# A change to a kernel

A Trainium2 kernel in raw Bass. Each change is traced through the code before it is run; then its result is given, and at the end why.

## The inputs

From the reference program:

~~~python
kernel_name = 'mk_conv_seq_d2_conv_nhwc128_r2_6e53fd'
~~~

The reference program's inputs, by name, type and shape:

~~~text
x: float32 [1, 256, 256, 64]
L0_conv_mask: float32 [1, 256, 256]
L0_conv_ln_w: float32 [64]
L0_conv_ln_b: float32 [64]
L0_conv_W_ap: float32 [64, 64]
L0_conv_b_ap: float32 [64]
L0_conv_W_ag: float32 [64, 64]
L0_conv_b_ag: float32 [64]
L0_conv_W_bp: float32 [64, 64]
L0_conv_b_bp: float32 [64]
L0_conv_W_bg: float32 [64, 64]
L0_conv_b_bg: float32 [64]
L0_conv_W_z: float32 [64, 64]
L0_conv_b_z: float32 [64]
L1_conv_ln1_w: float32 [64]
L1_conv_ln1_b: float32 [64]
L1_conv_left1: float32 [64, 64]
L1_conv_left2: float32 [64, 64]
L1_conv_right1: float32 [64, 64]
L1_conv_right2: float32 [64, 64]
L1_conv_ln2_w: float32 [64]
L1_conv_ln2_b: float32 [64]
L1_conv_out_w: float32 [64, 64]
L1_conv_gate: float32 [64, 64]
~~~

## The kernel

This version passes the check below. Parts that the changes do not touch are left out, as marked.

~~~python
from contextlib import ExitStack
import concourse.bass as bass
from concourse import mybir
F32 = mybir.dt.float32
BF16 = mybir.dt.bfloat16
ALU = mybir.AluOpType
ACT = mybir.ActivationFunctionType
P = 128
C = 64
N = 256
HALVES = N // P
EPS = 1e-5
ROOT_C = C ** 0.5
GUESS = float(0x5f375a86 - (1 << 30) - (1 << 22))
ROOT_FACTOR = 1.5 * ROOT_C
I32 = mybir.dt.int32
COLS = 8
STEPS = P // COLS
GRP = 16
GROUPS = P // GRP
CHUNKS = HALVES * GROUPS
CG = 8
GROUPS_C = C // CG
RING = 4
START = 4
def after(n):
    return START + 1 + n
QUADRANTS = [("z", 0, 0), ("z", 1, 0), ("z", 0, 1), ("z", 1, 1),
             ("x", 0, 0), ("x", 1, 0), ("x", 1, 1), ("x", 0, 1),
             ("p", 1, 1), ("p", 1, 0), ("p", 0, 0), ("p", 0, 1)]
X_BASE, P_BASE, LAST_BASE, M_END = 4 * STEPS, 8 * STEPS, 11 * STEPS, 12 * STEPS
def step(m):
    kind, rh, ch = QUADRANTS[m // STEPS]
    return kind, rh, ch, COLS * (m % STEPS)
def chunk_of(k):
    gens = [(0, "rhs", "col", 0), (0, "lhs", "row", 0), (0, "lhs", "row", 1), (0, "rhs", "col", 1)]
    if k < 4 * CHUNKS:
        layer, op, kind, half = gens[k // CHUNKS]
        i = k % CHUNKS
    elif k < 6 * CHUNKS:
        layer, op, kind, half = 1, ("lhs", "rhs")[k % 2], "row", 1
        i = (k - 4 * CHUNKS) // 2
    else:
        layer, op, kind, half = 1, ("rhs", "lhs")[k // CHUNKS - 6], "row", 0
        i = k % CHUNKS
    return layer, op, kind, half, i % GROUPS, i // GROUPS
DIRECT = CHUNKS
K_END = 8 * CHUNKS
LOAD_OF = {}
# ... lines 50 to 56 left out
FIRST_OF = {}
LAST_OF = {_k: _k for _k in range(DIRECT)}
# ... lines 59 to 61 left out
NEEDS = [2 * CHUNKS, 3 * CHUNKS, 4 * CHUNKS, 4 * CHUNKS, 6 * CHUNKS, 7 * CHUNKS, 8 * CHUNKS, 8 * CHUNKS]
RESTORED = {3: "lhs", 7: "rhs"}
UNITS = 2 * GROUPS_C
Z_LAGS = dict(load=-2, stats=0, centre=1, norm=2, high=2, low=3, turn_x=3, xt=4,
              col=4, store=5, project=4, gates=5, make=6)
X_LAGS = dict(turn=0, turn_out=0, mix=1, load=1, add=2, keep=3, stats=3, centre=5,
              norm=5, high=5, low=6, turn_x=7, xt=7, store=8, project=0, gates=0, make=1)
P_LAGS = dict(stats=-3, centre=-1, norm=0, turn=0, turn_out=1, mix=1, spread=-2,
              gate=0, gate_out=2, scale=2, load=2, residual=3, store=4, gate_load=-4, project=0, gates=1, make=1)
LATE_Z_LAGS = dict(Z_LAGS, turn_x=4, xt=5, col=5, store=6)
LAGS = {
    "z": Z_LAGS,
    "last z": LATE_Z_LAGS,
    "z in contraction": LATE_Z_LAGS,
    "second half": dict(LATE_Z_LAGS, project=0, gates=0, make=1, load=-4),
    "x with chunks": X_LAGS,
    "x alone": dict(X_LAGS, load=0, add=1, keep=2, stats=2, centre=4, norm=4, high=4,
                    low=5, turn_x=6, xt=6, store=7),
    "x every other tick": dict(X_LAGS, stats=4, centre=8, norm=8, high=8, low=9,
                               turn_x=10, xt=10, store=11),
    "p with chunks": P_LAGS,
    "p in contraction": dict(P_LAGS, gate_out=1, spread=-1, gate_load=-4),
    "p alone": dict(P_LAGS, gate_out=1, spread=-1, gate_load=-4),
}
def schedule():
    ticks = []
    def tick(phase, m=None, halves=(), unit=None, spill=None):
        ticks.append((phase, m, tuple(halves), unit, spill))
    def contraction(q, steps={}, spills={}):
        for u in range(UNITS):
            tick("z in contraction", steps.get(u), unit=(q, u), spill=spills.get(u))
# ... lines 93 to 101 left out
        tick("x with chunks", X_BASE + n, [64 + 2 * n, 65 + 2 * n])
    contraction(1)
    for n in range(STEPS):
        tick("x with chunks", X_BASE + STEPS + n, [96 + 2 * n, 97 + 2 * n])
    contraction(2)
    for n in range(STEPS):
        tick("x alone", X_BASE + 2 * STEPS + n)
    contraction(3)
    for n in range(2 * STEPS):
        tick("x every other tick", X_BASE + 3 * STEPS + n // 2 if n % 2 == 0 else None,
             [128 + 2 * n, 129 + 2 * n], spill=(1, 0, (n - 20) // 3) if n in (20, 23, 26, 29) else None)
    contraction(4, {}, {2 * n: (1, 1, n) for n in range(4)})
    for n in range(STEPS):
        tick("p with chunks", P_BASE + n, [192 + 2 * n, 193 + 2 * n])
# ... lines 116 to 128 left out
Z_LATE = 56
OTHERS_AT = 7
TICKS = schedule()
T_END = len(TICKS)
def due_stages():
    steps, halves, of_half = {}, {}, {}
    for t, (phase, m, hs, _, _) in enumerate(TICKS):
        for stage, lag in LAGS.get(phase, {}).items():
            if stage in ("project", "gates", "make"):
                for h in hs:
                    halves.setdefault((stage, t + lag), []).append(h)
                    of_half[(stage, h)] = t + lag
            elif m is not None:
                steps.setdefault((stage, t + lag), []).append(m)
                of_half[(stage, "step", m)] = t + lag
    return steps, halves, of_half
DUE_STEPS, DUE_HALVES, TICK_OF = due_stages()
def due(stage, t, kinds="zxp"):
    return [m for m in DUE_STEPS.get((stage, t), []) if step(m)[0] in kinds]
def due_halves(stage, t):
    return DUE_HALVES.get((stage, t), [])
def unit_at(t):
    return TICKS[t][3] if 0 <= t < T_END else None
MASK_FIRST, FIRST_MASKS = 22, 3 * C // 4
def first_masks_at(t):
    return range(max(0, t - MASK_FIRST), min(FIRST_MASKS, t - MASK_FIRST + 1))
VECTOR_MASKS = {0: ("lhs", 1, 2), 1: ("lhs", 0, 2), 2: ("rhs", 0, 2)}
EARLY = range(DIRECT + GROUPS, DIRECT + GROUPS + 6)
def ring_before(n):
    return n - 8 if n in (DIRECT + 14, DIRECT + 15) else n - 2
def ring_uses(n):
    return (n - DIRECT) // 2 + 1 - (3 if n >= DIRECT + 14 else 0)
def load_tick(n):
    layer, _, kind, half, group, other = chunk_of(FIRST_OF[n])
    last = 2 * STEPS + STEPS - 1 if n in EARLY else 0
    if kind == "row":
        last = STEPS * (QUADRANTS.index(("z" if layer == 0 else "x", half, other)) + 1) - 1
    else:
        last = X_BASE - 1
    stored = TICK_OF[("store", "step", last)]
    if n in EARLY:
        return stored + (n - EARLY[0]) // 2
    free = TICK_OF[("project", 2 * LAST_OF[ring_before(n)] + 1)]
    return max(stored, free)
LOADS_AT = {}
for _n in sorted(FIRST_OF):
    LOADS_AT.setdefault(load_tick(_n), []).append(_n)
def count_groups():
    groups, before = 0, {}
    for _, _, halves, unit, _ in TICKS:
        for h in halves:
            before[h] = groups
        if unit and unit[1] % 2:
            groups += 1
    return before
GROUPS_BEFORE = count_groups()
def first_after_contraction(h):
    return GROUPS_BEFORE[h] != GROUPS_BEFORE.get(h - 2, 0)
def centre_on_pool(m):
    return m < P_BASE
def triangle_layers(nc, x, mask, ln_w, ln_b, W_ap, b_ap, W_ag, b_ag, W_bp, b_bp, W_bg, b_bg,
# ... lines 190 to 192 left out
    xt_dram = [nc.dram_tensor(f"xt{n}", [HALVES, P, GROUPS, N, GRP], BF16).ap() for n in range(2)]
    xcol_dram = nc.dram_tensor("xcol", [HALVES, P, P, P], BF16).ap()
    x1_dram = nc.dram_tensor("x1", [N, N, C], F32).ap()
    spill_dram = [nc.dram_tensor(f"spill{n}", [P, HALVES, C, P], F32).ap() for n in range(2)]
    with ExitStack() as ctx:
        def sb(name, shape, dt=F32):
            return ctx.enter_context(nc.sbuf_tensor(name, shape, dt))
        def sem(name):
            return ctx.enter_context(nc.semaphore(name))
        operand = {"lhs": sb("lhs", [P, HALVES, C, P]), "rhs": sb("rhs", [P, HALVES, C, P])}
        quad = sb("quad", [P, P, C])
        last_quad = operand["lhs"][:, 0].rearrange("p c j -> p (c j)").rearrange(
            "p (g j c) -> p j g c", g=GROUPS_C, c=CG)
        chunk = sb("chunk", [P, 2, P * GRP], BF16)
        sig = sb("sig", [P, 2, C, COLS])
        masks = sb("masks", [P, 2, HALVES, N])
        mask_kj, mask_ki = masks[:, 0], masks[:, 1]
        xin = sb("xin", [P, RING, COLS, C])
        xc = sb("xc", [P, 2, COLS, C])
        split = sb("split", [P, 2, COLS, 2, C], BF16)
        gt = split[:, :, :, :, :].bitcast(F32).rearrange("p b t a c -> p b t (a c)")
        xt = sb("xt", [P, 2, GROUPS, GRP, GRP], BF16)
# ... lines 215 to 218 left out
        stats = sb("stats", [P, 4, COLS, 3])
        rstd = sb("rstd", [P, 2, 2, COLS])
        minus_var, guess, term = (sb(name, [P, 2, COLS]) for name in ("minus_var", "guess", "term"))
        ident = sb("ident", [P, P])
        ident_b = sb("ident_b", [P, P], BF16)
        ones_b = sb("ones_b", [P, P], BF16)
        w_lhs = [sb(f"w_lhs{n}", [P, 2, 2 * C], BF16) for n in range(2)]
        w_rhs = [sb(f"w_rhs{n}", [P, 2, 2 * C], BF16) for n in range(2)]
        w_gate = sb("w_gate", [P, 2, C], BF16)
        w_out = [sb(f"w_out{n}", [P, P]) for n in range(2)]
        bz_rows = sb("bz_rows", [P, C], BF16)
        ln2 = sb("ln2", [P, 2])
        banks = [ctx.enter_context(nc.psum_tensor(f"bank{n}", [P, 2, 512], F32)) for n in range(2)]
        ps_t = ctx.enter_context(nc.psum_tensor("ps_t", [P, COLS // 2, P], F32))
        ps_w = ctx.enter_context(nc.psum_tensor("ps_w", [P, COLS, C], F32))
        ps_x = ctx.enter_context(nc.psum_tensor("ps_x", [P, 2, COLS, P], BF16))
        ps_g = [ps_x[:, n].bitcast(F32).rearrange("p t c -> p (t c)").rearrange(
# ... lines 236 to 245 left out
        gchunk_landed = [sem(f"gchunk_landed{n}") for n in range(2)]
        gate_spread = sem("gate_spread")
        xt_stored = [sem(f"xt_stored{n}") for n in range(2)]
        col_done = sem("col_done")
        col_stored = [sem(f"col_stored{n}") for n in range(4)]
        spilled = [[sem(f"spilled{n}{kh}") for kh in range(HALVES)] for n in range(2)]
        restored = [sem(f"restored{n}") for n in range(2)]
        stats_done, newton, rooted = sem("stats_done"), sem("newton"), sem("rooted")
        centred_v, centred_p = sem("centred_v"), sem("centred_p")
        normed_v, normed_p, high_done, low_done = sem("normed_v"), sem("normed_p"), sem("high_done"), sem("low_done")
        x_turned, xt_done = sem("x_turned"), sem("xt_done")
        projected, gated, made = sem("projected"), sem("gated"), sem("made")
        masked_p, masked_v = sem("masked_p"), sem("masked_v")
        contracted, quad_done = sem("contracted"), sem("quad_done")
        turned, turned_out = sem("turned"), sem("turned_out")
# ... lines 261 to 263 left out
        def centred_by(m):
            return (centred_p, after(m)) if m < P_BASE else (centred_v, after(m - P_BASE))
        def normed_by(m):
            return (normed_v, after(m)) if m < X_BASE else (normed_p, after(m - X_BASE))
        def roots_of(pair):
            if OTHERS_AT + 5 <= 2 * pair < X_BASE:
                return ps_w[:, pair % 2, 0:2 * COLS].rearrange("p (s t) -> p s t", s=2)
            return rstd[:, pair % 2]
        def root_of(m):
            return roots_of(m // 2)[:, m % 2]
        scratch = quad[:, :, :].rearrange("p j c -> p (j c)")
        at = [0]
        def temp(rows, width):
            at[0] += width
            assert at[0] <= 6144
            return scratch[0:rows, at[0] - width:at[0]]
        staged = [scratch[:, 6144 + 512 * n:6144 + 512 * (n + 1)].bitcast(BF16) for n in range(4)]
        sig_staged = [sig[:, n].rearrange("p c t -> p (c t)").bitcast(BF16) for n in range(2)]
        SIG_STAGED = Z_LATE
        def col_buffer(m):
            if m < 2 * STEPS:
                return chunk[:, (m // 2) % 2, P * COLS * (m % 2):P * COLS * (m % 2 + 1)]
            if m < SIG_STAGED:
                return staged[m % 4]
            return sig_staged[m % 2]
# ... lines 289 to 306 left out
        PAIRED = X_BASE + 2 * STEPS + 1
        opair_2 = masks[:, 0].rearrange("p h n -> p (h n)").rearrange("p (n k) -> p n k", k=P)
        def opair_of(m):
            return opair_2 if PAIRED <= m < P_BASE and m % 2 else opair[:, :, :]
        def pairs_of_buffers(m):
            return 2 if PAIRED <= m < P_BASE else 1
        def gchunk_of(w):
            return gchunk if w < CHUNKS else chunk[:, w % 2]
        def column(v):
            return v.rearrange("(c a) -> c a", a=1)
        def row(v):
            return v.rearrange("(a c) -> a c", a=1)
        def set_loads(n):
            dst, wg, wv, bg, bv, layer = sets[n]
            todo = [(raw[n][:, 0:C], wg)]
            if wv is not None:
                todo.append((raw[n][:, C:2 * C], wv))
            if bg is not None:
                todo += [(bias_row[n][:, 0:C], row(bg)), (bias_row[n][:, C:2 * C], row(bv))]
            return todo
        def norm_loads(n):
            w, b = ((ln_w, ln_b), (ln1_w, ln1_b))[n]
            return [(norm_w[n], column(w)), (norm_b[n], column(b))]
        FIRST_SET, OTHER_SETS = 1, (0, 2, 3, 4)
# ... lines 331 to 333 left out
        act_loads = set_loads(2) + set_loads(3) + set_loads(4)
        for n, v in enumerate((ln2_w, ln2_b)):
            act_loads += [(ln2[h * C:(h + 1) * C, n:n + 1], column(v)) for h in range(2)]
        act_loads.append((bz, row(b_z).broadcast_to([P, C])))
        loads_diag = [(w_out[n][h * C:(h + 1) * C, h * C:(h + 1) * C], w)
                      for n, w in enumerate((W_z, out_w)) for h in range(2)]
        FIRST_LOADED = 16 * len(first_loads)
        LOADED = 16 * (len(loads) + len(act_loads) + len(loads_diag))
        def by_group(columns):
            return columns.rearrange("p (g j r) -> p j g r", g=GROUPS, r=GRP)
        def by_vector(columns):
            return columns.rearrange("p (j g r) -> p j g r", g=GROUPS, r=GRP)
        block = ctx.enter_context(nc.Block())
        @block.sync
        def _(sp):
            for s in x_stored:
                sp.sem_inc(s, 16)
            def load_x(m):
                kind, rh, ch, c0 = step(m)
                sp.wait_ge(*centred_by(m - RING))
                if m - RING >= X_BASE:
                    sp.wait_ge(x_stored[m % RING], 16 * ((m - RING - X_BASE) // RING + 2))
                if m == P_BASE:
                    for n in range(RING):
                        sp.wait_ge(x_stored[n], 16 * (4 * STEPS // RING + 1))
                src = x1_dram if kind == "p" else x3
                sp.dma_start(xin[:, m % RING], src[rh * P:(rh + 1) * P, ch * P + c0:ch * P + c0 + COLS, :]
                             ).then_inc(x_landed[m % RING], 16)
# ... lines 362 to 382 left out
            def load_gate(m):
                _, rh, ch, c0 = step(m)
                w = (m - P_BASE) // 2
                if w == 0:
                    for b in range(2):
                        sp.wait_ge(xt_stored[b], 16 * 32)
                if w == CHUNKS:
                    sp.wait_ge(projected, after(2 * K_END - 1))
                sp.wait_ge(gate_spread, after(w - 1 if w < CHUNKS else w - 2))
                sp.dma_start(gchunk_of(w).rearrange("p (g j r) -> p g j r", g=GROUPS, r=GRP),
                             xt_dram[1][rh, :, :, ch * P + c0:ch * P + c0 + GRP, :]
                             ).then_inc(gchunk_landed[w % 2], 16)
            def store_x(m):
                _, rh, ch, c0 = step(m)
                sp.wait_ge(added, after(m - X_BASE))
                sp.dma_start(x1_dram[rh * P:(rh + 1) * P, ch * P + c0:ch * P + c0 + COLS, :],
                             xin[:, m % RING]).then_inc(x_stored[m % RING], 16)
            def store_xt(m):
                kind, rh, ch, c0 = step(m)
                pair = m // 2
                sp.wait_ge(xt_done, after(m))
                sp.dma_start(xt_dram[kind == "x"][rh, :, :, ch * P + c0 - COLS:ch * P + c0 + COLS, :],
                             xt[:, pair % 2]).then_inc(xt_stored[pair % 2], 16)
            def store_cols(m):
                _, rh, _, c0 = step(m)
                sp.wait_ge(col_done, after(m))
                sp.dma_start(xcol_dram[rh, :, c0:c0 + COLS, :],
                             col_buffer(m).rearrange("p (j r) -> p j r", r=P)
                             ).then_inc(col_stored[m % 4], 16)
            def store_out(m):
                _, rh, ch, c0 = step(m)
                sp.wait_ge(summed, after(m - P_BASE))
                sp.dma_start(out3[rh * P:(rh + 1) * P, ch * P + c0:ch * P + c0 + COLS, :],
                             xin[:, m % RING]).then_inc(x_stored[m % RING], 16)
            def spill(layer, kh, part):
                if layer == 0:
                    if kh == 0:
                        sp.wait_ge(masked_p, 2 * C // 4 + C // 16 * (part + 1))
                    else:
                        sp.wait_ge(masked_v, UNITS // 4 * (part + 1))
                else:
                    sp.wait_ge(made, after(2 * (NEEDS[4] - (0 if kh else CHUNKS)) - 1))
                cs = slice(C // 4 * part, C // 4 * (part + 1))
                sp.dma_start(spill_dram[layer][:, kh, cs, :],
                             operand["lhs" if layer == 0 else "rhs"][:, kh, cs, :]
                             ).then_inc(spilled[layer][kh], 16)
            def restore(layer, group):
                q = 2 if layer == 0 else 6
                if group == 0:
                    for kh in range(HALVES):
                        sp.wait_ge(spilled[layer][kh], 16 * 4)
                sp.wait_ge(contracted, after(GROUPS_C * q + group))
                cs = slice(CG * group, CG * (group + 1))
                sp.dma_start(operand["lhs" if layer == 0 else "rhs"][:, :, cs, :],
                             spill_dram[layer][:, :, cs, :]).then_inc(restored[layer], 16)
            for m in range(RING):
                load_x(m)
            for dst, src in first_loads:
                sp.dma_start(dst, src).then_inc(first_loaded, 16)
            for dst, src in loads:
                sp.dma_start(dst, src).then_inc(loaded, 16)
            sp.wait_ge(zeroed, 1)
            for dst, src in loads_diag:
                sp.dma_start(dst, src).then_inc(loaded, 16)
            for t in range(T_END):
                for m in due("load", t):
# ... lines 449 to 471 left out
        @block.gpsimd
        def _(pool):
            g = nc.gpsimd
            for s in (centred_p, summed, normed_p):
                pool.sem_inc(s, START)
            g.memset(ident[:, :], 0.0).then_inc(idents, 1)
            for n in range(2):
                last = g.memset(w_out[n][:, :], 0.0)
            last.then_inc(zeroed, 1)
            g.memset(ones_b[:, :], 1.0).then_inc(idents, 1)
            pool.wait_ge(idents, 2)
            g.affine_select(out=ident[:, :], in_=ident[:, :], compare_op=ALU.not_equal, fill=1.0,
                            base=0, pattern=[[-1, P]], channel_multiplier=1).then_inc(idents, 1)
            def mask_operand(n):
                kh, c = n // (C // 4) % 2, 4 * (n % (C // 4))
                op, table = ("rhs", mask_kj) if n < 2 * C // 4 else ("lhs", mask_ki)
                if n == 0:
                    pool.wait_ge(ready, 2)
                if c == 0:
                    pool.wait_ge(made, after(CHUNKS * (n // (C // 4) + 1) - 1))
                part = operand[op][:, kh, c:c + 4, :]
                g.tensor_tensor(part, part, table[:, kh, 0:P].unsqueeze(1).broadcast_to([P, 4, P]),
                                ALU.mult).then_inc(masked_p, 1)
            def centre(m):
                h = m % 2
                pool.wait_ge(stats_done, after(m))
                pool.wait_ge(low_done, after(m - 2))
                g.tensor_tensor(xc[:, h, :, 1:], xin[:, m % RING, :, 1:],
                                stats[:, m % 4, :, 1:2].broadcast_to([P, COLS, C - 1]),
                                ALU.subtract).then_inc(centred_p, 1)
            def normalise(m):
                h, lo = m % 2, 0 if m >= P_BASE else 1
                pool.wait_ge(*centred_by(m))
                pool.wait_ge(rooted, after(m // 2))
                g.tensor_tensor(xc[:, h, :, lo:], xc[:, h, :, lo:],
                                root_of(m).unsqueeze(2).broadcast_to([P, COLS, C - lo]),
                                ALU.mult).then_inc(normed_p, 1)
            def add_residual(m):
                pool.wait_ge(scaled, after(m - P_BASE))
                pool.wait_ge(x_landed[m % RING], 16 * (m // RING + 1))
                g.tensor_tensor(xin[:, m % RING], xin[:, m % RING], gt[:, m % 2], ALU.add
                                ).then_inc(summed, 1)
            for t in range(T_END):
                for n in first_masks_at(t):
                    mask_operand(n)
                for m in due("centre", t, "zx"):
                    centre(m)
                for m in due("norm", t, "xp"):
                    normalise(m)
                for m in due("residual", t):
                    add_residual(m)
        @block.scalar
        def _(act):
            a = nc.scalar
            for s in (high_done, xt_done, col_done, gated, quad_done, turned_out, gate_sig,
                      gate_spread):
                act.sem_inc(s, START)
            for dst, src in act_loads:
                act.dma_start(dst, src).then_inc(loaded, 16)
            act.wait_ge(idents, 3)
            def gates(h):
                s = h % 2
                act.wait_ge(projected, after(h))
                act.wait_ge(made, after(h - 2))
                if h in (64, 65):
                    act.wait_ge(col_stored[s], 16 * STEPS // 2)
                    act.wait_ge(col_stored[s + 2], 16 * STEPS // 2)
                v = banks[s][:, :, :].rearrange("p b (t c) -> p c (b t)", c=2 * C)
                a.activation(sig[:, s], v[:, 0:C, :], ACT.Sigmoid).then_inc(gated, 1)
            def high(m):
                h = m % 2
                act.wait_ge(*normed_by(m))
                act.wait_ge(x_turned, after(m - 2))
                a.activation(split[:, h, :, 0, 1:], xc[:, h, :, 1:], ACT.Copy
                             ).then_inc(high_done, 1)
            def turn_out(m):
                o = m - X_BASE
                act.wait_ge(turned, after(o))
                act.wait_ge(mixed, after(o - pairs_of_buffers(m)))
                if m == PAIRED:
                    act.wait_ge(masked_v, 3 * UNITS)
                if m < P_BASE:
                    a.activation(opair_of(m), ps_t[:, :, :], ACT.Copy).then_inc(turned_out, 1)
                else:
                    a.activation(opair_of(m), ps_t[:, :, :], ACT.Identity, scale=ln2[:, 0:1],
                                 bias=ln2[:, 1:2]).then_inc(turned_out, 1)
            def xt_out(m):
                h, pair = m % 2, m // 2
                act.wait_ge(x_turned, after(m))
                if pair >= 2:
                    act.wait_ge(xt_stored[pair % 2], 16 * (pair // 2))
                a.activation(xt[:, pair % 2, :, COLS * h:COLS * (h + 1), :].rearrange("p g j r -> p j g r"),
                             ps_x[:, h].rearrange("p j (g r) -> p j g r", r=GRP), ACT.Copy
                             ).then_inc(xt_done, 1)
            def col_out(m):
# ... lines 567 to 574 left out
                else:
                    act.wait_ge(made, after(2 * NEEDS[0] - 1))
                    if m - 2 >= SIG_STAGED:
                        act.wait_ge(col_stored[(m - 2) % 4], 16 * ((m - 2 - 2 * STEPS) // 4 + 1))
                a.activation(col_buffer(m).rearrange("p (j r) -> p j r", r=P), ps_x[:, m % 2], ACT.Copy
                             ).then_inc(col_done, 1)
            def gate_out(m):
                n, h = m - P_BASE, m % 2
                act.wait_ge(gate_mm, after(n))
                act.wait_ge(summed, after(n - 2))
                if n < 2:
                    act.wait_ge(x_turned, after(P_BASE - 1))
                a.activation(gt[:, h], ps_g[h], ACT.Sigmoid).then_inc(gate_sig, 1)
            def spread_gate(m):
                w = (m - P_BASE) // 2
                act.wait_ge(gchunk_landed[w % 2], 16 * (w // 2 + 1))
                act.wait_ge(gate_mm, after(2 * w - 3))
                if w == 1:
                    act.wait_ge(mixed, after(4 * STEPS - 1))
                a.activation(by_vector(gspread[w % 2]), by_group(gchunk_of(w)), ACT.Copy).then_inc(gate_spread, 1)
            def fill_quadrant(e):
                q, n = e // GROUPS_C, e % GROUPS_C
                if e == 0:
                    for b in range(4):
                        act.wait_ge(col_stored[b], 16 * (SIG_STAGED - 2 * STEPS) // 4)
                if q in (5, 6) and n == 0:
                    act.wait_ge(*centred_by(P_BASE + (q - 4) * STEPS - 1))
                act.wait_ge(contracted, after(e))
                dst = last_quad[:, :, n] if q == 7 else quad[:, :, n * CG:(n + 1) * CG]
                a.activation(dst, banks[n % 2][:, :, :].rearrange("p b (c j) -> p j (b c)", j=P),
                             ACT.Copy).then_inc(quad_done, 1)
            for t in range(T_END):
                for m in due("xt", t):
                    xt_out(m)
                for m in due("gate_out", t):
                    gate_out(m)
                unit = unit_at(t - 1)
# ... lines 612 to 625 left out
        def _(dve):
# ... lines 627 to 630 left out
            def link(ins):
                chain[0] += 1
                ins.then_inc(prep_v, 1)
                dve.wait_ge(prep_v, chain[0])
# ... lines 635 to 639 left out
            def prepare_first():
                v.memset(fold, 0.0)
                link(v.memset(put_bias[0], 0.0))
                for h in range(2):
                    last = v.tensor_scalar(fold[:, h * C + 1:(h + 1) * C], ident[0:C, 1:C], ROOT_FACTOR, None,
                                           ALU.mult)
                link(last)
                for h in range(2):
                    v.memset(fold[0:1, h * C + 1:(h + 1) * C], -ROOT_FACTOR)
                dve.wait_ge(first_loaded, FIRST_LOADED)
                v.tensor_copy(put_bias[0][:, 0:1], norm_b[0])
                link(v.tensor_scalar(scaled_w[FIRST_SET], raw[FIRST_SET], norm_w[0], None, ALU.mult))
            def keep_first():
                w = sets[FIRST_SET][0]
                dve.wait_ge(prep_pe, 1)
                link(v.tensor_copy(w[:, 0, :], prep_ps[FIRST_SET]))
                v.tensor_tensor(w[:, 1, :], prep_ps[FIRST_SET], w[:, 0, :], ALU.subtract).then_inc(ready, 1)
            def prepare_others():
                v.memset(put_bias[1], 0.0)
                link(v.memset(bz_rows[:, :], 0.0))
                dve.wait_ge(loaded, LOADED)
                v.tensor_copy(put_bias[1][:, 0:1], norm_b[1])
                for n in OTHER_SETS:
                    last = v.tensor_scalar(scaled_w[n], raw[n], norm_w[sets[n][5]], None, ALU.mult)
                link(last)
            def prepare_bias():
                link(v.tensor_copy(bz_part[0], bz))
                link(v.tensor_tensor(bz_rest[0], bz, bz_part[0], ALU.subtract))
                link(v.tensor_copy(bz_part[1], bz_rest[0]))
                link(v.tensor_tensor(bz_rest[1], bz_rest[0], bz_part[1], ALU.subtract))
                link(v.tensor_copy(bz_part[2], bz_rest[1]))
                for n in range(3):
                    v.tensor_copy(bz_rows[32 * n:32 * n + 1, :], bz_part[n][32 * n:32 * n + 1, :])
# ... lines 673 to 685 left out
            def make(h):
# ... lines 687 to 693 left out
                    dve.wait_ge(spilled[0][1], 16 * 4)
                if h // 2 == 6 * CHUNKS:
                    dve.wait_ge(spilled[1][0], 16 * 4)
                if h // 2 == 6 * CHUNKS + GROUPS:
                    dve.wait_ge(spilled[1][1], 16 * 4)
                dve.wait_ge(gated, after(h))
                dst = operand[op][:, other, :, GRP * group + COLS * s:GRP * group + COLS * (s + 1)]
                ps = banks[s][:, :, :].rearrange("p b (t c) -> p c (b t)", c=2 * C)
                v.tensor_tensor(dst, ps[:, C:2 * C, :], sig[:, s], ALU.mult).then_inc(made, 1)
            def mask_unit(q, u):
                op, low_kh, high_kh = VECTOR_MASKS[q]
                table, half = (mask_ki, P * (q == 1)) if op == "lhs" else (mask_kj, P)
                dve.wait_ge(made, after(2 * NEEDS[q] - 1))
                part = operand[op][:, low_kh:high_kh, CG // 2 * u:CG // 2 * (u + 1), :]
                v.tensor_tensor(part, part, table[:, low_kh:high_kh, half:half + P].unsqueeze(2).broadcast_to(
                    [P, high_kh - low_kh, CG // 2, P]), ALU.mult).then_inc(masked_v, 1)
            def statistics(m):
                kind, _, _, c0 = step(m)
# ... lines 712 to 715 left out
                if kind == "x":
                    dve.wait_ge(added, after(m - X_BASE))
                if kind == "p":
                    dve.wait_ge(quad_done, after(GROUPS_C * (5 + (m - P_BASE) // STEPS) - 1))
                for c in range(0, COLS, 2):
                    if m >= LAST_BASE:
                        src = last_quad[:, c0 + c:c0 + c + 2].rearrange("p a g c -> p g c a")
                    elif kind == "p":
                        src = quad[:, c0 + c:c0 + c + 2, :].rearrange("p a c -> p c a")
                    else:
                        src = xin[:, m % RING, c:c + 2, :].rearrange("p a c -> p c a")
                    last = v.bn_stats(stats[:, m % 4, c:c + 2, :].rearrange("p a s -> p (a s)"), src)
                    if c == COLS - 2:
                        last.then_inc(stats_done, 1)
                    root_in_gap()
            unfinished = []
            def root(pair, n):
                before = 8 * pair
                if n == 0:
                    dve.wait_ge(rooted, after(pair - 1))
                    dve.wait_ge(stats_done, after(2 * pair + 1))
                    v.tensor_scalar(minus_var[:, :, :], stats[:, 2 * (pair % 2):2 * (pair % 2) + 2, :, 2],
                                    C * EPS, -0.5, ALU.add, ALU.mult).then_inc(newton, 1)
                if n == 1:
                    dve.wait_ge(newton, before + 1)
                    v.tensor_scalar(guess[:, :, :].bitcast(I32), minus_var[:, :, :].bitcast(I32),
                                    -0.5, GUESS, ALU.mult, ALU.add).then_inc(newton, 1)
                if n in (2, 6):
                    dve.wait_ge(newton, before + n)
# ... lines 745 to 765 left out
            def root_in_gap():
                if unfinished:
                    pair, n = unfinished.pop()
                    root(pair, n)
                    if n < 8:
                        unfinished.append((pair, n + 1))
            def add(m):
                dve.wait_ge(mixed, after(m - X_BASE))
                dve.wait_ge(x_landed[m % RING], 16 * (m // RING + 1))
                v.tensor_tensor(xin[:, m % RING], xin[:, m % RING], ps_w[:, :, :], ALU.add
                                ).then_inc(added, 1)
            def normalise(m):
                h = m % 2
                dve.wait_ge(*centred_by(m))
                dve.wait_ge(rooted, after(m // 2))
                v.tensor_tensor(xc[:, h, :, 1:], xc[:, h, :, 1:],
                                root_of(m).unsqueeze(2).broadcast_to([P, COLS, C - 1]),
                                ALU.mult).then_inc(normed_v, 1)
            def centre(m):
                h, c0 = m % 2, step(m)[3]
                if m - 2 >= P_BASE:
                    dve.wait_ge(turned, after(m - X_BASE - 2))
                else:
                    dve.wait_ge(low_done, after(m - 2))
                dve.wait_ge(stats_done, after(m))
                mean = stats[:, m % 4, :, 1:2]
                if m >= LAST_BASE:
                    v.tensor_tensor(xc[:, h].rearrange("p t (g c) -> p t g c", c=CG), last_quad[:, c0:c0 + COLS],
                                    mean.unsqueeze(3).broadcast_to([P, COLS, GROUPS_C, CG]),
                                    ALU.subtract).then_inc(centred_v, 1)
                else:
                    v.tensor_tensor(xc[:, h], quad[:, c0:c0 + COLS, :], mean.broadcast_to([P, COLS, C]),
                                    ALU.subtract).then_inc(centred_v, 1)
            def low(m):
                h = m % 2
                dve.wait_ge(high_done, after(m))
                v.tensor_tensor(split[:, h, :, 1, 1:], xc[:, h, :, 1:], split[:, h, :, 0, 1:],
                                ALU.subtract).then_inc(low_done, 1)
            def scale(m):
                n, h = m - P_BASE, m % 2
                dve.wait_ge(gate_sig, after(n))
                dve.wait_ge(mixed, after(m - X_BASE))
                v.tensor_tensor(gt[:, h], ps_w[:, :, :], gt[:, h], ALU.mult).then_inc(scaled, 1)
            for t in range(T_END):
                halves = due_halves("make", t)
# ... lines 811 to 862 left out
        def _(pe):
# ... lines 864 to 867 left out
            def prepare(n):
                w = C if sets[n][2] is None else 2 * C
                dst = prep_ps[n][:, 0:w]
                mm(dst, fold, scaled_w[n], start=True, stop=False)
                last = mm(dst, put_bias[sets[n][5]], raw[n], start=False, stop=sets[n][3] is None)
                if sets[n][3] is not None:
                    last = mm(dst, ident[0:1, :], bias_row[n], start=False, stop=True)
                return last
            def prepare_first():
                pe.wait_ge(prep_v, 3)
                pe.wait_ge(first_loaded, FIRST_LOADED)
                prepare(FIRST_SET).then_inc(prep_pe, 1)
            def prepare_others():
                pe.wait_ge(prep_v, 6)
                pe.wait_ge(loaded, LOADED)
                for n in OTHER_SETS:
                    prepare(n)
                for kh in range(HALVES):
                    for ih in range(HALVES):
                        last = nc.tensor.transpose(ps_t[:, 2 * kh + ih, :],
                                                   mask_kj[:, ih, kh * P:(kh + 1) * P], ident[:, :])
                last.then_inc(prep_pe, 1)
            def project(h):
# ... lines 891 to 908 left out
                if first_after_contraction(h):
                    pe.wait_ge(quad_done, after(GROUPS_BEFORE[h] - 2 + s))
                w = (w_lhs if op == "lhs" else w_rhs)[layer]
                ps = banks[s][:, :, :].rearrange("p b (t c) -> p (b t) c", c=2 * C)
# ... lines 913 to 921 left out
            def contract(q, u):
# ... lines 923 to 925 left out
                if q == 0:
                    pe.wait_ge(masked_p, FIRST_MASKS - UNITS + u + 1)
                if q in VECTOR_MASKS:
                    pe.wait_ge(masked_v, UNITS * q + u + 1)
                if part == 0:
                    if q in RESTORED:
                        pe.wait_ge(restored[0 if q < 4 else 1], 16 * (u // 2 + 1))
                    pe.wait_ge(quad_done, after(e - 2))
                bank = banks[(u // 2) % 2][:, :, :].rearrange("p b (c j) -> p (b c) j", j=P)
                for n in range(CG // 2 * part, CG // 2 * (part + 1)):
                    c = u // 2 * CG + n
                    for kh in range(HALVES):
                        last = mm(bank[:, n], operand["lhs"][:, kh, c, :], operand["rhs"][:, kh, c, :],
                                  start=kh == 0, stop=kh == HALVES - 1)
                if part == 1:
                    last.then_inc(contracted, 1)
            def turn(m):
                o, c0 = m - X_BASE, step(m)[3]
                pe.wait_ge(turned_out, after(o - 1))
                if m < P_BASE:
                    pe.wait_ge(quad_done, after(GROUPS_C * (o // STEPS + 1) - 1))
                    src = quad[:, c0:c0 + COLS, :].rearrange("p (a b) c -> p a (b c)", b=2)
                else:
                    pe.wait_ge(*normed_by(m))
                    src = xc[:, m % 2].rearrange("p (a b) c -> p a (b c)", b=2)
                for n in range(COLS // 2):
                    last = nc.tensor.transpose(ps_t[:, n, :], src[:, n, :], ident[:, :])
                last.then_inc(turned, 1)
            def mix(m):
                o = m - X_BASE
                pe.wait_ge(turned_out, after(o))
                pe.wait_ge(added, after(min(o - 1, 4 * STEPS - 1)))
                if m < P_BASE:
                    layer = 0
                    if o == 0:
                        pe.wait_ge(*normed_by(X_BASE - 1))
                    mm(ps_w[:, :, :], ones_b[:, :],
                       bz_rows[:, :].unsqueeze(1).broadcast_to([P, COLS, C]), start=True, stop=True)
                else:
                    layer = 1
                    pe.wait_ge(scaled, after(m - P_BASE - 1))
                for n in range(COLS // 2):
                    last = mm(ps_w[:, 2 * n:2 * n + 2, :], opair_of(m)[:, n, :], w_out[layer][:, :],
                              start=layer == 1, stop=True,
                              skip_group_check=layer == 0)
                last.then_inc(mixed, 1)
            def turn_x(m):
                h = m % 2
                pe.wait_ge(low_done, after(m))
                pe.wait_ge(xt_done, after(m - 2))
                pe.wait_ge(col_done, after(min(m - 2, X_BASE - 1)))
                for n in range(COLS):
                    last = nc.tensor.transpose(ps_x[:, h, n, :],
                                               split[:, h, n].rearrange("p a c -> p (a c)"),
                                               ident_b[:, :])
                last.then_inc(x_turned, 1)
            def gate_product(m):
                n, h = m - P_BASE, m % 2
                if n < 2:
                    pe.wait_ge(xt_done, after(P_BASE - 1))
                pe.wait_ge(gate_spread, after(n // 2))
                pe.wait_ge(gate_sig, after(n - 2))
                for c in range(COLS):
                    x_vec = gspread[(n // 2) % 2].rearrange("p (j r) -> p j r", r=P)[:, COLS * h + c, :]
                    mm(ps_g[h][:, c, :], x_vec, w_gate[:, 0, :], start=True, stop=False)
                    last = mm(ps_g[h][:, c, :], x_vec, w_gate[:, 1, :], start=False, stop=True)
                last.then_inc(gate_mm, 1)
# ... lines 993 to 1011 left out
_INS = ['x', 'L0_conv_mask', 'L0_conv_ln_w', 'L0_conv_ln_b', 'L0_conv_W_ap', 'L0_conv_b_ap',
# ... lines 1013 to 1016 left out
_OUTS = [((1, 256, 256, 64), 'float32')]
def kernel(**inputs):
# ... lines 1019 to 1024 left out
    for name in _INS:
        a = _np.ascontiguousarray(inputs[name])
        arrays[f"in_{name}_dram"] = a
        args.append(nc.dram_tensor(f"in_{name}_dram", a.shape, _mybir.dt.from_np(a.dtype), kind="ExternalInput").ap())
    for i, (shape, dtype) in enumerate(_OUTS):
        dt = _mybir.dt.from_np(_np.dtype(dtype))
        args.append(nc.dram_tensor(f"out_{i}_dram", shape, dt, kind="ExternalOutput").ap())
# ... lines 1032 to 1036 left out
~~~

## The check

Each version is built for the chip and then run in the instruction-level simulator with its race detector on. The run must end, and the outputs must be finite and agree with the reference within bounds. A version can fail by a data race, a semaphore race, a deadlock, NaN or inf, wrong values, a read of memory that it has not written, or a refusal by the build. The simulator fills memory that was never written with NaN and refuses most reads of bytes that still belong to an earlier tile.

## Change 1, to the kernel above

~~~diff
--- before.py
+++ after.py
@@ -75,8 +75,7 @@
     "z in contraction": LATE_Z_LAGS,
     "second half": dict(LATE_Z_LAGS, project=0, gates=0, make=1, load=-4),
     "x with chunks": X_LAGS,
-    "x alone": dict(X_LAGS, load=0, add=1, keep=2, stats=2, centre=4, norm=4, high=4,
-                    low=5, turn_x=6, xt=6, store=7),
+    "x in contraction": X_LAGS,
     "x every other tick": dict(X_LAGS, stats=4, centre=8, norm=8, high=8, low=9,
                                turn_x=10, xt=10, store=11),
     "p with chunks": P_LAGS,
@@ -105,8 +104,7 @@
         tick("x with chunks", X_BASE + STEPS + n, [96 + 2 * n, 97 + 2 * n])
     contraction(2)
     for n in range(STEPS):
-        tick("x alone", X_BASE + 2 * STEPS + n)
-    contraction(3)
+        tick("x in contraction", X_BASE + 2 * STEPS + n, unit=(3, n))
     for n in range(2 * STEPS):
         tick("x every other tick", X_BASE + 3 * STEPS + n // 2 if n % 2 == 0 else None,
              [128 + 2 * n, 129 + 2 * n], spill=(1, 0, (n - 20) // 3) if n in (20, 23, 26, 29) else None)
@@ -201,8 +199,18 @@
             return ctx.enter_context(nc.semaphore(name))
         operand = {"lhs": sb("lhs", [P, HALVES, C, P]), "rhs": sb("rhs", [P, HALVES, C, P])}
         quad = sb("quad", [P, P, C])
-        last_quad = operand["lhs"][:, 0].rearrange("p c j -> p (c j)").rearrange(
-            "p (g j c) -> p j g c", g=GROUPS_C, c=CG)
+        lhs_0 = operand["lhs"][:, 0].rearrange("p c j -> p (c j)")
+        quad_0 = quad[:, :, :].rearrange("p j c -> p (j c)")
+        def quadrant(q):
+            if q == 3:
+                return lhs_0.rearrange("p (c b n) -> p c b n", c=C, b=2)
+            if q == 7:
+                return quad_0.rearrange("p (g j c) -> p j g c", g=GROUPS_C, c=CG)
+            return (quad_0 if q < 4 else lhs_0).rearrange("p (j c) -> p j c", c=C)
+        def operand_of(layer, op, kh):
+            if layer == 1 and op == "lhs" and kh == 0:
+                return quad_0.rearrange("p (c j) -> p c j", j=P)
+            return operand[op][:, kh]
         chunk = sb("chunk", [P, 2, P * GRP], BF16)
         sig = sb("sig", [P, 2, C, COLS])
         masks = sb("masks", [P, 2, HALVES, N])
@@ -226,6 +234,7 @@
         w_rhs = [sb(f"w_rhs{n}", [P, 2, 2 * C], BF16) for n in range(2)]
         w_gate = sb("w_gate", [P, 2, C], BF16)
         w_out = [sb(f"w_out{n}", [P, P]) for n in range(2)]
+        w_pairs = sb("w_pairs", [P, P])
         bz_rows = sb("bz_rows", [P, C], BF16)
         ln2 = sb("ln2", [P, 2])
         banks = [ctx.enter_context(nc.psum_tensor(f"bank{n}", [P, 2, 512], F32)) for n in range(2)]
@@ -249,7 +258,7 @@
         col_done = sem("col_done")
         col_stored = [sem(f"col_stored{n}") for n in range(4)]
         spilled = [[sem(f"spilled{n}{kh}") for kh in range(HALVES)] for n in range(2)]
-        restored = [sem(f"restored{n}") for n in range(2)]
+        restored = [sem(f"restored{n}") for n in range(GROUPS_C)]
         stats_done, newton, rooted = sem("stats_done"), sem("newton"), sem("rooted")
         centred_v, centred_p = sem("centred_v"), sem("centred_p")
         normed_v, normed_p, high_done, low_done = sem("normed_v"), sem("normed_p"), sem("high_done"), sem("low_done")
@@ -337,6 +346,7 @@
         act_loads.append((bz, row(b_z).broadcast_to([P, C])))
         loads_diag = [(w_out[n][h * C:(h + 1) * C, h * C:(h + 1) * C], w)
                       for n, w in enumerate((W_z, out_w)) for h in range(2)]
+        loads_diag += [(w_pairs[h:P:2, h * C:(h + 1) * C], W_z) for h in range(2)]
         FIRST_LOADED = 16 * len(first_loads)
         LOADED = 16 * (len(loads) + len(act_loads) + len(loads_diag))
         def by_group(columns):
@@ -434,7 +444,7 @@
                 sp.wait_ge(contracted, after(GROUPS_C * q + group))
                 cs = slice(CG * group, CG * (group + 1))
                 sp.dma_start(operand["lhs" if layer == 0 else "rhs"][:, :, cs, :],
-                             spill_dram[layer][:, :, cs, :]).then_inc(restored[layer], 16)
+                             spill_dram[layer][:, :, cs, :]).then_inc(restored[group], 16)
             for m in range(RING):
                 load_x(m)
             for dst, src in first_loads:
@@ -475,8 +485,8 @@
             for s in (centred_p, summed, normed_p):
                 pool.sem_inc(s, START)
             g.memset(ident[:, :], 0.0).then_inc(idents, 1)
-            for n in range(2):
-                last = g.memset(w_out[n][:, :], 0.0)
+            for w in (*w_out, w_pairs):
+                last = g.memset(w[:, :], 0.0)
             last.then_inc(zeroed, 1)
             g.memset(ones_b[:, :], 1.0).then_inc(idents, 1)
             pool.wait_ge(idents, 2)
@@ -516,10 +526,10 @@
                     mask_operand(n)
                 for m in due("centre", t, "zx"):
                     centre(m)
+                for m in due("residual", t):
+                    add_residual(m)
                 for m in due("norm", t, "xp"):
                     normalise(m)
-                for m in due("residual", t):
-                    add_residual(m)
         @block.scalar
         def _(act):
             a = nc.scalar
@@ -597,12 +607,19 @@
                 if e == 0:
                     for b in range(4):
                         act.wait_ge(col_stored[b], 16 * (SIG_STAGED - 2 * STEPS) // 4)
+                if q == 4 and n == 0:
+                    act.wait_ge(turned, after(4 * STEPS - 1))
                 if q in (5, 6) and n == 0:
                     act.wait_ge(*centred_by(P_BASE + (q - 4) * STEPS - 1))
                 act.wait_ge(contracted, after(e))
-                dst = last_quad[:, :, n] if q == 7 else quad[:, :, n * CG:(n + 1) * CG]
-                a.activation(dst, banks[n % 2][:, :, :].rearrange("p b (c j) -> p j (b c)", j=P),
-                             ACT.Copy).then_inc(quad_done, 1)
+                src = banks[n % 2][:, :, :].rearrange("p b (c j) -> p (b c) j", j=P)
+                if q == 3:
+                    dst = quadrant(3)[:, n * CG:(n + 1) * CG]
+                    src = src.rearrange("p c (n b) -> p c b n", b=2)
+                else:
+                    dst = quadrant(7)[:, :, n] if q == 7 else quadrant(q)[:, :, n * CG:(n + 1) * CG]
+                    src = src.rearrange("p c j -> p j c")
+                a.activation(dst, src, ACT.Copy).then_inc(quad_done, 1)
             for t in range(T_END):
                 for m in due("xt", t):
                     xt_out(m)
@@ -697,7 +714,9 @@
                 if h // 2 == 6 * CHUNKS + GROUPS:
                     dve.wait_ge(spilled[1][1], 16 * 4)
                 dve.wait_ge(gated, after(h))
-                dst = operand[op][:, other, :, GRP * group + COLS * s:GRP * group + COLS * (s + 1)]
+                if h // 2 == 4 * CHUNKS:
+                    dve.wait_ge(turned, after(3 * STEPS - 1))
+                dst = operand_of(layer, op, other)[:, :, GRP * group + COLS * s:GRP * group + COLS * (s + 1)]
                 ps = banks[s][:, :, :].rearrange("p b (t c) -> p c (b t)", c=2 * C)
                 v.tensor_tensor(dst, ps[:, C:2 * C, :], sig[:, s], ALU.mult).then_inc(made, 1)
             def mask_unit(q, u):
@@ -719,9 +738,9 @@
                     dve.wait_ge(quad_done, after(GROUPS_C * (5 + (m - P_BASE) // STEPS) - 1))
                 for c in range(0, COLS, 2):
                     if m >= LAST_BASE:
-                        src = last_quad[:, c0 + c:c0 + c + 2].rearrange("p a g c -> p g c a")
+                        src = quadrant(7)[:, c0 + c:c0 + c + 2].rearrange("p a g c -> p g c a")
                     elif kind == "p":
-                        src = quad[:, c0 + c:c0 + c + 2, :].rearrange("p a c -> p c a")
+                        src = quadrant(4)[:, c0 + c:c0 + c + 2].rearrange("p a c -> p c a")
                     else:
                         src = xin[:, m % RING, c:c + 2, :].rearrange("p a c -> p c a")
                     last = v.bn_stats(stats[:, m % 4, c:c + 2, :].rearrange("p a s -> p (a s)"), src)
@@ -790,11 +809,11 @@
                 dve.wait_ge(stats_done, after(m))
                 mean = stats[:, m % 4, :, 1:2]
                 if m >= LAST_BASE:
-                    v.tensor_tensor(xc[:, h].rearrange("p t (g c) -> p t g c", c=CG), last_quad[:, c0:c0 + COLS],
+                    v.tensor_tensor(xc[:, h].rearrange("p t (g c) -> p t g c", c=CG), quadrant(7)[:, c0:c0 + COLS],
                                     mean.unsqueeze(3).broadcast_to([P, COLS, GROUPS_C, CG]),
                                     ALU.subtract).then_inc(centred_v, 1)
                 else:
-                    v.tensor_tensor(xc[:, h], quad[:, c0:c0 + COLS, :], mean.broadcast_to([P, COLS, C]),
+                    v.tensor_tensor(xc[:, h], quadrant(4)[:, c0:c0 + COLS], mean.broadcast_to([P, COLS, C]),
                                     ALU.subtract).then_inc(centred_v, 1)
             def low(m):
                 h = m % 2
@@ -929,13 +948,13 @@
                     pe.wait_ge(masked_v, UNITS * q + u + 1)
                 if part == 0:
                     if q in RESTORED:
-                        pe.wait_ge(restored[0 if q < 4 else 1], 16 * (u // 2 + 1))
+                        pe.wait_ge(restored[u // 2], 16 * (1 + q // 4))
                     pe.wait_ge(quad_done, after(e - 2))
                 bank = banks[(u // 2) % 2][:, :, :].rearrange("p b (c j) -> p (b c) j", j=P)
                 for n in range(CG // 2 * part, CG // 2 * (part + 1)):
                     c = u // 2 * CG + n
                     for kh in range(HALVES):
-                        last = mm(bank[:, n], operand["lhs"][:, kh, c, :], operand["rhs"][:, kh, c, :],
+                        last = mm(bank[:, n], operand_of(q // 4, "lhs", kh)[:, c, :], operand["rhs"][:, kh, c, :],
                                   start=kh == 0, stop=kh == HALVES - 1)
                 if part == 1:
                     last.then_inc(contracted, 1)
@@ -944,28 +963,31 @@
                 pe.wait_ge(turned_out, after(o - 1))
                 if m < P_BASE:
                     pe.wait_ge(quad_done, after(GROUPS_C * (o // STEPS + 1) - 1))
-                    src = quad[:, c0:c0 + COLS, :].rearrange("p (a b) c -> p a (b c)", b=2)
+                    if o < 3 * STEPS:
+                        src = quadrant(0)[:, c0:c0 + COLS].rearrange("p (a b) c -> p a (b c)", b=2)
+                    else:
+                        src = quadrant(3)[:, :, :, c0 // 2:c0 // 2 + COLS // 2].rearrange("p c b n -> p n (c b)")
                 else:
                     pe.wait_ge(*normed_by(m))
                     src = xc[:, m % 2].rearrange("p (a b) c -> p a (b c)", b=2)
                 for n in range(COLS // 2):
-                    last = nc.tensor.transpose(ps_t[:, n, :], src[:, n, :], ident[:, :])
+                    last = nc.tensor.transpose(ps_t[:, n, :], src[:, n], ident[:, :])
                 last.then_inc(turned, 1)
             def mix(m):
                 o = m - X_BASE
                 pe.wait_ge(turned_out, after(o))
                 pe.wait_ge(added, after(min(o - 1, 4 * STEPS - 1)))
                 if m < P_BASE:
-                    layer = 0
+                    layer, w = 0, w_out[0] if o < 3 * STEPS else w_pairs
                     if o == 0:
                         pe.wait_ge(*normed_by(X_BASE - 1))
                     mm(ps_w[:, :, :], ones_b[:, :],
                        bz_rows[:, :].unsqueeze(1).broadcast_to([P, COLS, C]), start=True, stop=True)
                 else:
-                    layer = 1
+                    layer, w = 1, w_out[1]
                     pe.wait_ge(scaled, after(m - P_BASE - 1))
                 for n in range(COLS // 2):
-                    last = mm(ps_w[:, 2 * n:2 * n + 2, :], opair_of(m)[:, n, :], w_out[layer][:, :],
+                    last = mm(ps_w[:, 2 * n:2 * n + 2, :], opair_of(m)[:, n, :], w[:, :],
                               start=layer == 1, stop=True,
                               skip_group_check=layer == 0)
                 last.then_inc(mixed, 1)
~~~

### Trace

1. Hunks in order.
 - LAGS: "x alone" is dropped; "x in contraction" = X_LAGS.
 - schedule: 16 x ticks (o = 32..47) now each carry unit (3, n).
 - Views: `quadrant(q)` and `operand_of` re-home quadrants and layer-1 lhs kh 0 over `lhs_0` and `quad_0`.
 - `w_pairs` [P, P] F32 is new, with its memset and two loads.
 - `restored` becomes eight semaphores, one per group.
 - Pool: `residual` moves before `norm`.
 - fill_quadrant: wait on `turned` at q 4; new destinations and a split source at q 3.
 - make: wait on `turned` at k = 64; `operand_of` destination.
 - statistics and centre: read `quadrant(4)` and `quadrant(7)`.
 - contract: per-group `restored`; lhs through `operand_of`.
 - turn and mix: q 3 pairs with stride 64; `w_pairs` for o >= 48.

2. Lags. "x with chunks" already runs X_LAGS at one step per tick. Call the first merged tick t0. Step 47 is at t0+15 and its norm at t0+20. Step 48 is at t0+16 with stats at t0+20 and centre at t0+24, so step order holds. Load(m) at t+1 waits for centre(m-4), due at t+1 on Pool, and for the store of m-4 at t-1. Neither depends on load(m). The draining of root pieces is partly left out.

3. Does PE block against ACT in the merged ticks? turn(32) needs `quad_done` after(23). ACT fills e = 23 at t0 from `unit_at(t - 1)`, needing only `contracted` 23, issued by PE at t0-1. contract(3, 0), e = 24, needs after(22). turn(m) needs turned_out(o-1) from the previous tick. Every wait points at an earlier PE or ACT action, so no cycle shows.

4. Can the q 3 fill destroy data still wanted? It writes `quadrant(3)[:, n * CG:(n + 1) * CG]`, that is lhs kh 0 channels 8n..8n+7, 1024 floats. contract(3, 2n) and (3, 2n+1) read exactly those channels, and `act.wait_ge(contracted, after(e))` follows their last matmul. Group 0 touches channels 0..7, group 4 touches 32..39, group 7 touches 56..63. x steps 32..47 meanwhile read q 2 from `quad`, which q 3 no longer overwrites. This is what permits the merge.

5. Restores. Layer 0 group g waits `contracted` after(16+g), then raises `restored[g]` to 16; contract q 3 waits 16 * (1 + 0) = 16. Layer 1 raises it to 32 and q 7 waits 16 * 2 = 32. The second DMA waits for contracted after(48+g), behind PE's q 3 wait, so no two increments compete. The Trainium skill's DMA page says that only the full 16 of one transfer means that the data has landed, and warns against two transfers in flight on one semaphore; one semaphore per group meets that. The SP loop that issues restores is left out. The restores' printed waits need only q 2, which PE finishes before t0.

6. Layer-1 lhs kh 0 now lives in `quad_0`. The first make there is k = 64: i = 0, other = 0, op lhs. It waits for `turned` after(47): every quad-reading turn, o = 0..47. Those turns waited for fills through e = 23, so both the reads and the ACT writes precede it. `h // 2 == 64` covers h = 128 and 129. PE issues turn(47) at t0+15, while make 128 is due at t0+17, so the wait can be met. Its other guards are partly left out. For k >= 80 lhs kh 1 is written as before.

7. `lhs_0` after q 3. q 4 fills with "p (j c)", crossing channel regions, so all q 3 turns must be over: `turned` after(63) at n = 0 does that. q 5 and q 6 wait for centring of P steps 15 and 31. q 7 goes to `quad_0`: block g spans 1024 floats at 1024g, the same span as lhs channels 8g..8g+7, freed by `contracted`. Statistics for the last 16 steps wait for after(63), all eight q 7 fills.

8. Is the pair permutation right? The source view has j = 2n + b; memory holds c*128 + b*64 + n. turn takes columns (c b): strides 128 and 64 merge into stride 64, count 128. Row 2c+b of the transpose is column c0 + 2n + b of channel c, with n counted from c0 // 2. `w_pairs[h:P:2, h * C:(h + 1) * C]` puts W_z[c, d] at row 2c+h, column hC+d. The product gives position b of the pair at b*C + d, matching `ps_w[:, 2 * n:2 * n + 2, :]`. For c0 = 0, n = 0 the columns are j = 0, 1; for c0 = 120, n index 60 gives j = 120, 121, and index 63 gives 126, 127. Values agree.

9. Operand legality. The fill source is [P, 8, 2, 64] with strides 128, 1, 2, and the destination is contiguous; three free dimensions fit. The transpose input and output are fp32, 128 by 128. The strided partition step is in dim 0 of a DMA destination, not of a compute operand; the Trainium skill's DMA rules object only to partition steps in later dimensions. W_z is [64, 64], matching 64 rows from either start.

10. Who writes `w_pairs` before PE reads? Pool memsets it as the third of three; `zeroed` rides on that last one, and SP waits on it before the diag loads. `loads_diag +=` stands before LOADED, so the total grows by 32, and PE waits for LOADED in prepare_others before any mix. The off-pattern entries are zero.

11. Space. Big buffers: 65536*2 + 32768 + 8192 + 4096*2 + 8192 + 4096*2 + 8192 = 204800 bytes. The small printed ones come to 384 + 128 + 192 + 512 + 256*2 + 1024*2 + 256 + 1024 + 128 + 8 = 5192, and `w_pairs` adds 512: 210504. An `opair` of its own (2048) would make 212552, against about 212,800 for the Trainium skill's about 208 KiB. Lines 215 to 218 are left out, so the total is not formed exactly; this leaves about 280 bytes.

12. Chunk loads with the shorter timeline. k = 80 (other = 1) needs x step 47, stored at t0+23, and is projected at t0+32. Its slot frees when the chunk of k = 76 and 77 is projected, near t0+29. Load falls after store and before use. The xt buffers are guarded by `act.wait_ge(xt_stored[pair % 2], ...)`, so a later store cannot stand in for an earlier one.

13. Pool swap. At tick t residual(m-3) needs scaled(m-3), DVE work of t-1, whose chain starts from norm(m-3), already past. Moving it ahead of norm(m) releases `summed` sooner. PSUM use is disjoint: contraction uses `banks`, the x steps use ps_t, ps_w and ps_x, which add up to 4+1+1+2 banks.

14. Weighing. No certain fault was met. The riskiest new access is the q 3 fill into `lhs_0` during live contraction, closed by `act.wait_ge(contracted, after(e))`; next is make into `quad_0`, closed by the wait on `turned` after(47). Residual risks are the narrow SBUF margin and the tick loops left out. The forecast is a pass.

Verdict before the run: it passes the check (chance of passing: 82 in 100).

### Result

The version passed the check.

## Why change 1 passed

A near version failed with a semaphore race:

~~~text
SemaphoreRace: PE (I-14490) waits for semaphore $138 restored0 >= 32, which can be met by SP (I-761) (incremented it to 32) and also by SP (I-761) (incremented it to 32), SP (I-765) (incremented it to 48), SP (I-785) (incremented it to 128): on hardware the wait may pass after either.
~~~

From that version to this one:

~~~diff
--- before.py
+++ after.py
@@ -259,5 +259,5 @@
         col_stored = [sem(f"col_stored{n}") for n in range(4)]
         spilled = [[sem(f"spilled{n}{kh}") for kh in range(HALVES)] for n in range(2)]
-        restored = [sem(f"restored{n}") for n in range(2)]
+        restored = [sem(f"restored{n}") for n in range(GROUPS_C)]
         stats_done, newton, rooted = sem("stats_done"), sem("newton"), sem("rooted")
         centred_v, centred_p = sem("centred_v"), sem("centred_p")
@@ -445,5 +445,5 @@
                 cs = slice(CG * group, CG * (group + 1))
                 sp.dma_start(operand["lhs" if layer == 0 else "rhs"][:, :, cs, :],
-                             spill_dram[layer][:, :, cs, :]).then_inc(restored[layer], 16)
+                             spill_dram[layer][:, :, cs, :]).then_inc(restored[group], 16)
             for m in range(RING):
                 load_x(m)
@@ -949,5 +949,5 @@
                 if part == 0:
                     if q in RESTORED:
-                        pe.wait_ge(restored[0 if q < 4 else 1], 16 * (u // 2 + 1))
+                        pe.wait_ge(restored[u // 2], 16 * (1 + q // 4))
                     pe.wait_ge(quad_done, after(e - 2))
                 bank = banks[(u // 2) % 2][:, :, :].rearrange("p b (c j) -> p (b c) j", j=P)
~~~

The easiest place to break was the restore count. Several restore DMAs of one layer can be in flight together: `restore` itself waits only for its own `contracted` value (group 0 also for the spills). The code rule is that a DMA increment which a `wait_ge` does not count, and which may still be in flight at that wait, must be ordered after that wait or after the increments that it counts.

With `restored[layer]` and `16 * (u // 2 + 1)`, group 1's 32 can be filled by other groups. The near run's message says so: `restored0 >= 32` can be met by I-761, and also with I-765 and I-785 having gone to 48 and 128. The Trainium skill's DMA page states the same hazard on hardware: two DMAs in flight on one semaphore can satisfy a wait before the awaited data has landed.

The new version uses `.then_inc(restored[group], 16)` and `16 * (1 + q // 4)`. Each semaphore then gets one DMA per layer: 16 before q 3, 32 before q 7. Layer 1's DMA waits for `contracted` after(48+g), behind PE's q 3 wait for that group, so the increments cannot compete.

The starting kernel had the shared semaphore and passed. There 16 "x alone" ticks separated `contraction(2)` from `contraction(3)`. That gap likely put PE's q 3 waits behind all eight increments; the SP loop that would show it is left out.

The trace in hindsight. The forecast was right. Step 5 decided it: it found one transfer per semaphore per layer and cited the in-flight warning, which is the near version's fault.

Two statements are false. Step 5: "The restores' printed waits need only q 2"; for group 0, `restore` also waits for `spilled[layer][kh]` at 64 for both halves. Step 6: "For k >= 80 lhs kh 1 is written as before"; k = 112 to 119 are lhs with other = 0, so they write kh 0, now in `quad_0`.

The counts in steps 2, 11 and 12 recompute. Step 11 guessed at `opair`; steps 2, 5 and 12 leaned on left-out lines. The pass settles the space margin and, in the simulator, the merged ticks.

To carry over. When a change removes the gap between issuing several DMAs and waiting for them one by one, check whether they share a semaphore; a partial count on a shared one does not name which transfer has landed, unless the later increments are ordered after the counted ones or after the wait.
